# A change to a kernel

A Trainium2 kernel in raw Bass. Each change is traced through the code before it is run; then its result is given, and at the end why.

## The inputs

The reference program's inputs, by name, type and shape:

~~~text
x: float32 [6250, 96]
src: int32 [100000]
dst: int32 [100000]
edge_attr_32: float32 [100000, 32]
edge_weight: float32 [100000]
L0_gnn_mW1: float32 [128, 96]
L0_gnn_mb1: float32 [96]
L0_gnn_mW2: float32 [96, 96]
L0_gnn_mb2: float32 [96]
L0_gnn_gW1: float32 [128, 96]
L0_gnn_gb1: float32 [96]
L0_gnn_gW2: float32 [96, 1]
L0_gnn_gb2: float32 [1]
L0_gnn_uW1: float32 [192, 96]
L0_gnn_ub1: float32 [96]
L0_gnn_uW2: float32 [96, 96]
L0_gnn_ub2: float32 [96]
L0_gnn_ln_g: float32 [96]
L0_gnn_ln_b: float32 [96]
L1_gnn_W: float32 [96, 96]
L1_gnn_b: float32 [96]
~~~

## The kernel

This version passes the check below. Parts that the changes do not touch are left out, as marked.

~~~python
import concourse.bass as bass
from concourse import mybir
from contextlib import ExitStack
P = 128
N, E = 6250, 100000
ND, ED = 96, 32
TG = 8
GE = TG * P
TURNS = -(-E // (2 * GE))
NG = 2 * TURNS
NT = NG * TG
NB = -(-N // P)
NP = NB * P
W = 80
NW = -(-NP // W)
AW = NP + 2 * W
VC = ND + 2
HC = 2 * ND
SLOTS = 8
ROUNDS = NG // SLOTS
LEFT = NG % SLOTS
LAG = 2
LAST = 4
REST = NT - -(-E // P)
WD = 12
HH = -(-NB // 2)
HW = HH * WD
TW = TG * WD
# ... lines 29 to 35 left out
DENSE = [SITES[i] for i in SITE]
KIND = ["B" if (MAKE * d - MAKE) % len(SITE) < MAKE else "P" for d in range(len(SITE))]
NTURN = len(DENSE)
BUILT = [d for d in range(NTURN) if KIND[d] == "B"]
STORED = [d for d in range(NTURN) if KIND[d] == "P"]
# ... lines 41 to 47 stand in the diff
DT0 = len(SITES) * TG
DT = DT0 + NE * TG
CELL_AT = 2
BATCHES = NG - CELL_AT
MADE = (2, 3)
# ... lines 53 to 56 left out
WCH = 26
EPS = 1e-5
ROOT_SEED = float(0x5F3759DF)
def second_pass():
# ... lines 61 to 70 left out
    place = {g: n for n, g in enumerate(order)}
    added = {g: q for q, turn in enumerate(turns) for g in turn}
    parts = []
    for b in [0] + list(range(1, NB, 3)):
        n = 1 if b == 0 else 3
        needs = range(min(2 * (b + n - 1) + 3, NG))
        parts.append((b, n, max(added[g] for g in needs), max(place[g] for g in needs) + 1))
    return turns, place, parts
# ... lines 79 to 82 left out
def gnn_kernel(nc, t, out):
# ... lines 84 to 87 left out
    ds = bass.ds
    x1s_table = nc.dram_tensor("x1s_table", [NP, ND], fp32, kind="Internal").ap()
    x1s_early = nc.dram_tensor("x1s_early", [(DONE_B + 1) * P, ND], fp32, kind="Internal").ap()
    b_table = nc.dram_tensor("b_table", [len(STORED) * P, TG * CELLS], fp32, kind="Internal").ap()
    ctx = ExitStack()
    with ctx:
        def sb(name, shape, dt=fp32):
            return ctx.enter_context(nc.sbuf_tensor(name, shape, dt))
        def sem(name):
            return ctx.enter_context(nc.semaphore(name))
        ident = sb("ident", [P, P])
        before = sb("before", [P, NG])
# ... lines 100 to 136 left out
        wide = sb("wide", [P, NP])
        x_t = wide[0:ND + 1, :]
        x_nat = sb("x_nat", [P, NB, ND])
        x1b = sb("x1b", [P, NB, ND])
        dinv = sb("dinv", [P, NB])
        acc1 = sb("acc1", [VC, AW])
        idx = sb("idx", [P, NT], i32)
        idx_early = sb("idx_early", [P, NE * TG], i32)
        rows = [sb(f"rows{v}", [P, TG, ND]) for v in range(SLOTS)]
        edges_1 = sb("edges_1", [P, 2 * (GE + TG * HC + TG * VC)])
        HID0, VALS0 = 2 * GE, 2 * (GE + TG * HC)
        feat = [edges_1[:, GE * u:GE * (u + 1)] for u in range(2)]
        hid = [edges_1[:, HID0 + TG * HC * u:HID0 + TG * HC * (u + 1)].rearrange("p (k c) -> p k c", k=TG) for u in range(2)]
        vals = [edges_1[:, VALS0 + TG * VC * u:VALS0 + TG * VC * (u + 1)].rearrange("p (k c) -> p k c", k=TG) for u in range(2)]
        unit_b = [a[:, 0:TG * CELLS] for a in (edges_1, wide)]
        hot_place = shared[:, 0:TG * CELLS].rearrange("p (k c) -> p k c", k=2 * TG)
        hot_low = shared[:, TG * CELLS:TG * (CELLS + P)].rearrange("p (k c) -> p k c", k=TG)
        RING = sum(MADE)
        ring_place = shared[:, 0:RING * CELLS].rearrange("p (k c) -> p k c", k=2 * RING)
# ... lines 156 to 162 stand in the diff
        hot = [sb(f"hot{u}", [P, TG, W]) for u in range(2)]
        logit = [sb(f"logit{u}", [P, TG]) for u in range(2)]
        squash = [sb(f"squash{u}", [P, TG]) for u in range(2)]
        prod = sb("prod", [P, TG, ND])
# ... lines 167 to 173 left out
        node8 = shared[0:NG, 4300:4300 + TW].rearrange("p (k j) -> p k j", k=TG)
        node_of = sb("node_of", [TW, NG])
        src_low = sb("src_low", [P, DT])
        cell = sb("cell", [P, DT, 2])
        sum_rows = sb("sum_rows", [TW, ND])
        sum_cols = sb("sum_cols", [ND, TW])
        hot_node = sb("hot_node", [TW, W])
        far_rel = sb("far_rel", [P, TG])
        far_hot = shared[:, 3520:3520 + TG * W].rearrange("p (k w) -> p k w", k=TG)
        agg_t = sb("agg_t", [ND, 3 * P])
        upd_t = sb("upd_t", [ND + 1, 2 * P])
        wsum = sb("wsum", [P, 2 * P])
        h = sb("h", [P, LAST, ND])
        h_g = sb("h_g", [P, LAST, ND])
        h2 = sb("h2", [P, LAST, ND])
# ... lines 189 to 199 stand in the diff
        def psum_pair(name):
            return ctx.enter_context(nc.psum_tensor(name, [P, 2, 512], fp32))
        ps_pair = [psum_pair("ps_xt"), psum_pair("ps_hid")]
        ps_xt = [ps_pair[0][:, k, :] for k in range(2)]
# ... lines 204 to 206 left out
        ps_bt = psum("ps_bt")
        ps_bn = psum("ps_bn")
# ... lines 209 to 240 left out
        s_wsum = sem("s_wsum")
# ... lines 242 to 246 left out
        s_updr = sem("s_updr")
        s_xs = sem("s_xs")
        s_xst = sem("s_xst")
        s_xstc = sem("s_xstc")
        s_xsw = sem("s_xsw")
# ... lines 252 to 291 left out
        def run(eng, step1, step2, end1, usual2, even=None, odd=None, block1_a=None, block1_b=None, close1=None, finish1=None,
                block2_a=None, block2_b=None, close2=None):
            def beside(g):
                lag = even if g % 2 == 0 else odd
                return None if lag is None or g // 2 < lag else g // 2 - lag
            def general(step, first, block_a, block_b, close, finish):
                for v in range(first, SLOTS):
                    step(0, v, False, None)
                with eng.Fori(1, ROUNDS) as k:
                    for v in range(SLOTS):
                        step(k, v, False, None)
                for v in range(LEFT):
                    step(ROUNDS, v, False, None)
                if close is not None:
                    close()
                block_a(0)
                with eng.Fori(1, NB) as b:
                    block_a(b)
                    if block_b is not None:
                        block_b(b - 1)
                if block_b is not None:
                    block_b(NB - 1)
                if finish is not None:
                    finish()
            step1(0, 0, True, None)
            eng.wait_ge(s_steer, 1)
            hard = eng.value_load(steer[0:1, 3 * NG:3 * NG + 1], min_val=0, max_val=NG * NW)
            with eng.If(hard < 1):
                for g in range(1, NG):
                    step1(g // SLOTS, g % SLOTS, True, beside(g))
                end1()
                usual2()
            with eng.Else():
                general(step1, 1, block1_a, block1_b, close1, finish1)
                general(step2, 0, block2_a, block2_b, close2, None)
        def group_rows(k, v):
            last = isinstance(k, int) and SLOTS * k + v == NG - 1
            return 16 * (TG * (k + 1) - (REST if last else 0))
# ... lines 330 to 332 left out
        x1s_view = x1s_table.rearrange("(b p) c -> p b c", p=P)
# ... lines 334 to 342 left out
        def raw_sums(d):
            return ps_pair[stored_at(d) % 2][0:ND, 0, 0:TW]
        WTS = [(w1[:, 0:ND], t["mW1"]), (w1[:, ND:HC], t["gW1"]),
# ... lines 346 to 352 left out
               (w_gcn[:, :], t["W"]), (ln_g[:, :], t["ln_g"]), (ln_b[:, :], t["ln_b"]),
# ... lines 354 to 358 left out
        def _(sp):
            sp.dma_start(idx[:, 0:IDX_FIRST], t["src_t"][:, 0:IDX_FIRST]).then_inc(s_idx[0], 16)
            sp.dma_start(dst_rows[:, :], t["dst_rows"]).then_inc(s_win_in, 16)
            sp.dma_start(feat[0][ND:P, :], edge_view[:, 0, :]).then_inc(s_edge[0], 16)
            for dst, src in WTS[:N_W1]:
                sp.dma_start(dst, src).then_inc(s_w1, 16)
            sp.dma_start(idx[:, IDX_FIRST:NT], t["src_t"][:, IDX_FIRST:NT]).then_inc(s_idx[1], 16)
            sp.dma_start(dst_i[:, :], t["dst_t"]).then_inc(s_dst, 16)
            sp.dma_start(weight[:, :], t["weight_t"]).then_inc(s_dst, 16)
            for dst, src in WTS[N_W1:]:
                sp.dma_start(dst, src).then_inc(s_wts, 16)
            sp.dma_start(feat[1][ND:P, :], edge_view[:, 1, :]).then_inc(s_edge[1], 16)
            sp.dma_start(x_t[:, :], t["x_t"]).then_inc(s_nodes, 16)
            sp.dma_start(x_nat[:, :, :], t["x_nat"].rearrange("(b p) c -> p b c", p=P)).then_inc(s_nodes, 16)
            sp.wait_ge(s_zero, 1)
            sp.dma_start(x1s_early[DONE_B * P:(DONE_B + 1) * P, :], y[:, 0, :]).then_inc(s_zeroed, 16)
            def load(d, h):
                if d < NTURN and KIND[d] == "P":
                    p, half = STORED.index(d), slice(TG * HW * h, TG * HW * (h + 1))
                    sp.dma_start(unit_b[d % 2][:, half], b_table[P * p:P * (p + 1), half]).then_inc(s_loaded[d % 2][h], 16)
            def outputs(q):
                for first, n, ready, _ in PARTS:
                    if ready == q:
                        for m in range(n):
                            sp.wait_ge(s_y, first + m + 1)
                            sp.dma_start(out_view[:, first + m, :], y[:, m, :]).then_inc(s_out, 16)
            def end1():
                for n in range(BATCHES):
                    for i in range(FIRST[n], FIRST[n + 1]):
                        p, k = i // TG, i % TG
# ... lines 389 to 395 stand in the diff
                for i in range(READY):
                    sp.wait_ge(s_stored[i], 16 * (FIRST[BATCHES] // READY))
# ... lines 398 to 406 stand in the diff
                    sp.wait_ge(s_rowsum, q + 1)
                    load(q + 2, 1)
                    outputs(q - 1)
                outputs(NTURN - 1)
            sp.wait_ge(s_steer, 1)
            hard = sp.value_load(steer[0:1, 3 * NG:3 * NG + 1], min_val=0, max_val=NG * NW)
            with sp.If(hard < 1):
                end1()
        @block.gpsimd
        def _(pool):
# ... lines 417 to 422 left out
            def gathers(g, slot, table, rows_sem, n):
                last = g == NG - 1
                for k in range(TG - (REST if last else 0)):
                    nc.gpsimd.indirect_dma_start(
                        out=rows[slot][:, k, :], out_offset=None, in_=table,
# ... lines 428 to 434 left out
            gathers(0, 0, t["x_nat"], s_rows, 0)
            n_const += const(nc.gpsimd.memset(ident[:, :], 0.0))
# ... lines 437 to 439 left out
            n_const += const(nc.gpsimd.iota(win_i[:, :], [[W, NW]], base=0, channel_multiplier=0))
            n_const += const(nc.gpsimd.iota(due_i[:, :], [[0, 1]], base=-P // 2, channel_multiplier=P // 2))
            pool.wait_ge(s_const, n_const)
            n_const += const(nc.gpsimd.affine_select(out=ident[:, :], in_=ident[:, :], compare_op=ALU.not_equal, fill=1.0,
# ... lines 444 to 449 left out
            for g in range(1, NG):
# ... lines 451 to 454 left out
                gathers(g, g % SLOTS, t["x_nat"], s_rows, g % SLOTS)
            pool.wait_ge(s_steer, 1)
            hard = pool.value_load(steer[0:1, 3 * NG:3 * NG + 1], min_val=0, max_val=NG * NW)
            with pool.If(hard < 1):
                pool.wait_ge(s_zeroed, 16)
                pool.wait_ge(s_early, 16 * DONE_B)
                for i in range(NE):
# ... lines 462 to 464 left out
                pool.wait_ge(s_xsw, 16 * NB)
                for i, g in enumerate(GATHERED):
                    if i >= SLOTS:
                        pool.wait_ge(s_acc2, PLACE[GATHERED[i - SLOTS]] + 1)
                    if i >= NE:
                        gathers(g, slot_of(i), x1s_table, s_rows2, i % SLOTS)
            with pool.Else():
                pool.wait_ge(s_xt, NG)
                pool.wait_ge(s_xsw, 16 * NB)
# ... lines 474 to 478 left out
        def _(pe):
            pe.wait_ge(s_const, N_CONST)
            pe.wait_ge(s_spread, 1)
            nc.tensor.matmul(ps_bn[:, 0:3 * NG + 1], ones[0:NG, :], spread[:, :], start=True, stop=True).then_inc(s_bcast, 1)
            pe.wait_ge(s_spread8, 1)
            nc.tensor.matmul(ps_bt[:, 0:DT], ones[0:NG, :], spread8[:, :], start=True, stop=True)
            nc.tensor.transpose(ps_bt[0:TW, DT:DT + NG], flat(node8[:, :, :]), ident[0:NG, 0:NG]).then_inc(s_bcast8, 1)
            def window(g, u, easy, lhs, rws, acc_sem, win_sem, far_hot_sem, far_win_sem):
                wait(pe, acc_sem, g)
                for k in range(TG):
                    mm = nc.tensor.matmul(ps_win[0:rws, 0:W], lhs[:, k, :], hot[u][:, k, :],
                                          start=(k == 0), stop=(k == TG - 1))
                mm.then_inc(win_sem, 1)
                if easy:
                    return
                more = pe.value_load(steer[0:1, ds(NG + g, 1)], min_val=0, max_val=NW - 1)
                with pe.If(more > 0):
                    done = pe.value_load(steer[0:1, ds(2 * NG + g, 1)], min_val=0, max_val=NW * NG)
                    with pe.Fori(1, more + 1) as w:
                        pe.wait_ge(far_hot_sem, done + w)
                        for k in range(TG):
                            mm = nc.tensor.matmul(ps_win[0:rws, 0:W], lhs[:, k, :], far_hot[:, k, :],
                                                  start=(k == 0), stop=(k == TG - 1))
                        mm.then_inc(far_win_sem, 1)
            def window1(g, u, easy):
                pe.wait_ge(s_vals, g + 1)
                window(g, u, easy, vals[u], VC, s_acc, s_win, s_far_hot, s_far_win)
            def transposes(k, v):
# ... lines 507 to 509 left out
                for m in range(TG):
                    mm = nc.tensor.transpose(ps_xt[m // 4][0:ND, P * (m % 4):P * (m % 4 + 1)], rows[v][:, m, :], ident[:, :])
                mm.then_inc(s_xt, 1)
            def step1(k, v, easy, b):
                g, u = SLOTS * k + v, v % 2
# ... lines 515 to 521 stand in the diff
                if building:
                    tile_cells(FIRST[n], 0, n, g)
                for half in range(2):
                    if half == 0:
                        if building and n > 0:
                            pe.wait_ge(s_tile_out, FIRST[n])
                        if isinstance(g, int) and g == 0:
# ... lines 529 to 543 left out
                    late = more or isinstance(g, int) and g >= NG - 2
                    if half == late and not (isinstance(g, int) and g == NG - 1):
# ... lines 546 to 548 left out
                    for also in beside[2 * half:2 * half + 2]:
                        if also is not None:
                            also()
                    if u == 0 and half == 0 and not (isinstance(g, int) and g == 0):
                        window1(g - 2, 0, easy)
                if u == 0 and not (isinstance(g, int) and g == 0):
                    window1(g - 1, 1, easy)
# ... lines 556 to 558 left out
            def tile_cells(i, pair, n, g):
                if i == FIRST[n]:
                    pe.wait_ge(s_tile_hot, n + 1)
                    pe.wait_ge(s_feat, g + 1)
                for m in range(2):
                    mm = nc.tensor.matmul(ps_pair[pair][:, m, 0:HW], ring_low[:, i % RING, :], ring_place[:, 2 * (i % RING) + m, :],
# ... lines 565 to 573 stand in the diff
                    pe.wait_ge(s_wts, WTS_LANDED)
                    pe.wait_ge(s_nodes, 32)
                    pe.wait_ge(s_fill, 1)
                wait(pe, s_xstc, copied)
                nc.tensor.matmul(ps_bt[0:ND, 0:P * n], mw2[:, :], acc1[0:ND + 1, ds(P * b, P * n)],
                                 start=True, stop=True).then_inc(s_agg, n)
            def upd_in(b, n, slot, read):
                pe.wait_ge(s_aggc, b + n)
                nc.tensor.matmul(ps_bt[0:ND, P * n:2 * P * n], uw1x[:, :], x_t[:, ds(P * b, P * n)], start=True, stop=False)
                nc.tensor.matmul(ps_bt[0:ND, P * n:2 * P * n], uw1a[:, :], agg_t[:, 0:P * n],
                                 start=False, stop=True).then_inc(s_upre, n)
                wait(pe, s_updr, read)
                pe.wait_ge(s_wsum, b + n)
                for m in range(n):
                    nc.tensor.matmul(ps_bn[:, VC * (slot + m) + ND:VC * (slot + m) + ND + 1], wsum[ND:VC, P * m:P * (m + 1)],
                                     pick_w[ND:VC, :], start=True, stop=True)
            def upd_out(b, n, slot):
                pe.wait_ge(s_ugelu, b + n)
                for m in range(n):
                    nc.tensor.matmul(ps_bn[:, VC * (slot + m):VC * (slot + m) + ND], upd_t[:, P * m:P * (m + 1)], uw2[:, :],
                                     start=True, stop=True).then_inc(s_upd, 1)
            def block1a(b):
                agg(b, 1, NG, b - 1)
                upd_in(b, 1, 0, b)
                upd_out(b, 1, 0)
# ... lines 599 to 610 left out
            def dense_sums(d, chunks):
                if d == 0 and chunks[0] == 0:
                    pe.wait_ge(s_xs, NB - LAST)
# ... lines 614 to 619 left out
                for c in chunks:
                    if KIND[d] == "P" and c % HH == 0:
                        pe.wait_ge(s_loaded[d % 2][c // HH], 16 * sum(e % 2 == d % 2 for e in STORED if e <= d))
                    if KIND[d] == "B":
                        mm = nc.tensor.matmul(ps_bt[0:TW, 0:ND], unit_b[d % 2][:, TW * c:TW * (c + 1)], x_nat[:, c, :],
                                              start=(c == 0), stop=(c == NB - 1))
                    else:
                        mm = nc.tensor.matmul(raw_sums(d), x_nat[:, c, :],
# ... lines 628 to 630 left out
                if chunks[-1] == NB - 1:
                    mm.then_inc(s_rowsum, 1)
            def close1():
                window1(NG - 2, 0, False)
                window1(NG - 1, 1, False)
# ... lines 636 to 652 stand in the diff
                nc.tensor.transpose(ps_bt[0:ND, 2 * P:3 * P], x_nat[:, b, :] if easy else xs[:, :], ident[:, :]).then_inc(s_xst, 1)
            def step2(k, v, easy, b):
                g, u = SLOTS * k + v, v % 2
                pe.wait_ge(s_rows2[v], group_rows(k, v))
                pe.wait_ge(s_hot2, g + 1)
                window(g, u, easy, rows[v], ND, s_acc2, s_win2[u], s_far_hot2, s_far_win2)
            def block2(b, n=1):
                pe.wait_ge(s_sum2, b + n)
                wait(pe, s_finr, b)
                for m in range(n):
                    nc.tensor.matmul(ps_bn[:, VC * m:VC * m + ND], agg_t[:, P * m:P * (m + 1)], w_gcn[:, :],
# ... lines 664 to 678 left out
            def turn_over(d):
                if KIND[d] == "P":
                    pe.wait_ge(s_raw, STORED.index(d) + 1)
                    wait(pe, s_rowsumc, d)
                    nc.tensor.transpose(ps_bt[0:TW, 0:ND], sum_cols[:, :], ident[0:ND, 0:ND]).then_inc(s_turned, 1)
            def place_sums(d):
# ... lines 685 to 687 left out
                nc.tensor.matmul(ps_win[0:ND, W * col:W * (col + 1)], sum_rows[:, :], hot_node[:, :],
                                 start=True, stop=True).then_inc(s_win3, 1)
            def gathered_sums(i, n, col):
# ... lines 691 to 694 left out
                for k in range(TG):
                    mm = nc.tensor.matmul(ps_win[0:ND, W * col:W * (col + 1)], rows[slot_of(i)][:, k, :], hot[i % 2][:, k, :],
# ... lines 697 to 708 left out
            def early_sums(e):
# ... lines 710 to 712 left out
                for c in range(LATE_B):
                    mm = nc.tensor.matmul(ps_bt[0:TW, ND * e:ND * (e + 1)], early_b[e % 2][:, TW * c:TW * (c + 1)],
                                          x_nat[:, DONE_B + c, :], start=(c == 0), stop=(c == LATE_B - 1))
                mm.then_inc(s_early_sums, 1)
            def early_placed():
                pe.wait_ge(s_early_rows, 1)
                pe.wait_ge(s_early_node, 1)
                for e in range(NE):
                    nc.tensor.matmul(ps_win[0:ND, W * (e + 1):W * (e + 2)], early_rows[:, e, :], early_node[:, e, :],
                                     start=True, stop=True)
            def early_part():
                early_cells(0)
                early_cells(1)
                for e in range(NE):
                    early_sums(e)
                    if e + 2 < NE:
# ... lines 729 to 734 left out
            def usual2():
                for q, turn in enumerate(TURNS2):
# ... lines 737 to 742 left out
                    elif q == 0:
                        pe.wait_ge(s_xs, NB)
                        dense_sums(0, range(NB - LAST, NB))
# ... lines 746 to 753 left out
                        outputs(q - 1)
                        dense_sums(q, range(SUMS_AFTER, NB))
                        if q == NTURN - 1:
                            gathered_of(turn)
# ... lines 758 to 764 stand in the diff
            def copy_rows(g, u):
                act.wait_ge(s_xt, g + 1)
                nc.scalar.activation(feat[u][0:ND, :].rearrange("p (m c) -> p m c", m=2), ps_pair[0][0:ND, :, :], ACT.Copy).then_inc(s_feat, 1)
            def step1(k, v, easy, b):
                g, u = SLOTS * k + v, v % 2
                if isinstance(g, int) and g == 0:
                    copy_rows(0, 0)
                wait(act, s_vals, g - 1)
                beside = spaced([] if b is None else [None, lambda: block1b(b)] if u == 0 else
                                [lambda: copy_sums(b, 1), None, lambda: upd_gelu(b, 1)])
                building = easy and g >= CELL_AT
# ... lines 776 to 779 left out
                for half in range(2):
# ... lines 781 to 785 left out
                    late = more or isinstance(g, int) and g >= NG - 2
                    if half == late and not (isinstance(g, int) and g == NG - 1):
                        copy_rows(g + 1, 1 - u)
                    if half == (0 if isinstance(g, int) and g == NG - 1 else u) and not (isinstance(g, int) and g == 0):
                        squash1(g - 1, 1 - u)
                    for also in beside[2 * half:2 * half + 2]:
                        if also is not None:
# ... lines 793 to 795 left out
                if not (isinstance(g, int) and g >= NG - 2):
                    act.dma_start(feat[u][ND:P, :], edge_view[:, ds(g + 2, 1), :].rearrange("p o c -> p (o c)")).then_inc(s_edge[u], 16)
# ... lines 798 to 800 left out
            def copy_sums(b, n):
                wait(act, s_upd, b)
                act.wait_ge(s_agg, b + n)
                nc.scalar.activation(agg_t[:, 0:P * n], ps_bt[0:ND, 0:P * n], ACT.Copy).then_inc(s_aggc, n)
                nc.scalar.activation(wsum[ND:VC, 0:P * n], acc1[ND:VC, ds(P * b, P * n)], ACT.Copy).then_inc(s_wsum, n)
            def upd_gelu(b, n):
                act.wait_ge(s_upre, b + n)
                nc.scalar.activation(upd_t[0:ND, 0:P * n], ps_bt[0:ND, P * n:2 * P * n], ACT.Gelu).then_inc(s_ugelu, n)
            def block1a(b):
                copy_sums(b, 1)
                upd_gelu(b, 1)
            def tile_copy(i, pair):
                act.wait_ge(s_tile_cells, i + 1)
                wait(act, s_stored[i % READY], 16 * (i // READY))
                nc.scalar.activation(ready_b[i % READY].rearrange("p (m x) -> p m x", m=2),
                                     ps_pair[pair][:, :, 0:HW], ACT.Copy).then_inc(s_tile_out, 1)
            def cells2(d, k):
                act.wait_ge(s_cells, TG * BUILT.index(d) + k + 1)
                nc.scalar.activation(unit_b[d % 2].rearrange("p (h c k j) -> p h c k j", h=2, k=TG, j=WD)[:, :, :, k, :],
                                     ps_pair[pair_of(d, k)][:, :, 0:HW].rearrange("p h (c j) -> p h c j", j=WD),
                                     ACT.Copy).then_inc(s_cellc, 1)
            def close1():
                squash1(NG - 1, 1)
            def end1():
                squash1(NG - 1, 1)
                copy_sums(NB - 2, 2)
# ... lines 827 to 838 stand in the diff
                act.dma_start(x1s_view[:, ds(b, 1), :], x_nat[:, ds(b, 1), :] if easy else xs[:, :].rearrange("p (o c) -> p o c", o=1)).then_inc(s_xsw, 16)
                act.wait_ge(s_xst, b + 1)
                nc.scalar.activation(acc1[0:ND, ds(P * b, P)], ps_bt[0:ND, 2 * P:3 * P], ACT.Copy).then_inc(s_xstc, 1)
            def step2(k, v, easy, b):
                pass
            def block2(b, added, n=1):
                act.wait_ge(s_acc2, added)
                wait(act, s_fin, b)
                nc.scalar.activation(agg_t[:, 0:P * n], acc1[0:ND, ds(P * b, P * n)], ACT.Copy).then_inc(s_sum2, n)
            def block2b(b):
                b = at(act, b)
                act.wait_ge(s_y, b + 1)
                act.dma_start(out_view[:, ds(b, 1), :], y[:, 0:1, :]).then_inc(s_out, 16)
# ... lines 852 to 855 left out
            def rows_done(d):
# ... lines 857 to 861 left out
                nc.scalar.activation(sum_rows[:, :], ps_bt[0:TW, 0:ND], ACT.Copy).then_inc(s_rowsumc, 1)
# ... lines 863 to 865 left out
            def dense2(d):
# ... lines 867 to 876 left out
                else:
# ... lines 878 to 881 left out
                    nc.scalar.activation(sum_cols[:, :], raw_sums(d), ACT.Copy).then_inc(s_raw, 1)
            def early_part():
                for e in range(NE):
                    act.wait_ge(s_early_cells, 2 * e + 2)
                    wait(act, s_early_sums, e - 1)
                    for m in range(2):
                        half = ps_pair[e % 2][:, m, 0:TG // 2 * LATE_C].rearrange("p (k c j) -> p c k j", k=TG // 2, j=WD)
                        made = early_b[e % 2].rearrange("p (c m k j) -> p c m k j", m=2, k=TG // 2, j=WD)[:, :, m, :, :]
                        done = nc.scalar.activation(made, half, ACT.Copy)
                    done.then_inc(s_early_out, 1)
                act.wait_ge(s_early_sums, NE)
                nc.scalar.activation(early_rows, ps_bt[0:TW, 0:NE * ND].rearrange("p (e c) -> p e c", e=NE), ACT.Copy).then_inc(s_early_rows, 1)
            def usual2():
                for q in range(NTURN):
                    dense2(q)
                    if q == FIRST_BUILT:
# ... lines 898 to 904 stand in the diff
        def _(dve):
            nc.vector.memset(b1_split[:, :, :], 0.0)
            nc.vector.memset(rin[:, :], 1.0)
            nc.vector.memset(chosen[:, :], 0.0)
# ... lines 909 to 932 left out
            link(nc.vector.tensor_tensor(chosen[:, :], chosen[:, :], ident[0:NG, 0:NG], ALU.mult))
# ... lines 934 to 939 left out
            nc.vector.tensor_scalar(spread[:, 0:NG], ident[0:NG, 0:NG], lo[:, :], None, ALU.mult)
            nc.vector.tensor_scalar(spread[:, NG:2 * NG], ident[0:NG, 0:NG], extra[:, :], None, ALU.mult)
# ... lines 942 to 950 left out
            for m, r in enumerate(STARTS):
                nc.vector.tensor_tensor(at_sites(spread8)[:, :, m, :],
                                        own(ident[0:NG, 0:NG])[:, :, r:r + 1].to_broadcast([NG, rows_of, TG]),
                                        lo8[:, :].rearrange("p (o k) -> p o k", o=1).to_broadcast([NG, rows_of, TG]), ALU.mult)
            for e, g in enumerate(EARLY):
                nc.vector.tensor_scalar(of_early(spread8, e), lo8[:, :], ident[0:NG, g:g + 1], None, ALU.mult)
# ... lines 957 to 960 left out
            nc.vector.tensor_copy(steer[0:1, :], ps_bn[0:1, 0:3 * NG + 1])
            link(nc.vector.tensor_copy(lo_all[:, :], ps_bn[:, 0:NG]))
# ... lines 963 to 969 left out
            for k in range(3):
                link(nc.vector.tensor_copy(b1_hi[:, :, :], rest[:, :, :]))
                link(nc.vector.tensor_scalar(b1_part[:, :, :], b1_hi[:, :, :], ident[0:3, k:k + 1], None, ALU.mult))
# ... lines 973 to 979 left out
            nc.vector.memset(step[:, 0:1], 0.0).then_inc(s_bias, 1)
# ... lines 981 to 983 left out
            nc.vector.memset(step[:, 1:2], 0.0).then_inc(s_steer, 1)
# ... lines 985 to 1011 left out
            nc.vector.tensor_scalar(cell[:, DT0:DT, 1:2], cell[:, DT0:DT, 0:1], float(-DONE_B * WD), None, ALU.add).then_inc(s_bcast8, 1)
            def over_window(ap):
                return ap.rearrange("p (k o) -> p k o", o=1).to_broadcast([P, TG, W])
            def one_hot(place, rel):
                return nc.vector.tensor_tensor(
                    place[:, :, :], over_window(rel),
                    places_ps[:, 0:W].rearrange("p (o w) -> p o w", o=1).to_broadcast([P, TG, W]), ALU.is_equal)
            def weigh_hot(place, g, easy):
                if easy:
                    by = weight_ps[:, TG * (g % WCH):TG * (g % WCH + 1)]
                else:
                    by = weight[:, ds(TG * g, TG)]
                return nc.vector.tensor_tensor(place[:, :, :], place[:, :, :], over_window(by), ALU.mult)
            def take_window(acc, rws, g, u, easy, win_sem, win_count, acc_sem, far_hot_sem, far_win_sem, weigh):
                first_node = dve.value_load(steer[0:1, ds(g, 1)], min_val=0, max_val=NP - 1)
                nc.vector.drain()
                dve.wait_ge(win_sem, win_count)
                added = nc.vector.tensor_tensor(acc[0:rws, ds(first_node, W)], acc[0:rws, ds(first_node, W)],
                                                ps_win[0:rws, 0:W], ALU.add)
                if easy:
                    added.then_inc(acc_sem, 1)
                    return
                more = dve.value_load(steer[0:1, ds(NG + g, 1)], min_val=0, max_val=NW - 1)
                with dve.If(more > 0):
                    done = dve.value_load(steer[0:1, ds(2 * NG + g, 1)], min_val=0, max_val=NW * NG)
                    with dve.Fori(1, more + 1) as w:
                        nc.vector.drain()
                        nc.vector.tensor_scalar(far_rel[:, :], dst_rel[:, ds(TG * g, TG)], win_off[:, ds(w, 1)], None,
# ... lines 1040 to 1048 left out
                        node = nc.s_assert_within(dve.snap(first_node + w * W), 0, AW - W)
                        nc.vector.tensor_tensor(acc[0:rws, ds(node, W)], acc[0:rws, ds(node, W)],
                                                ps_win[0:rws, 0:W], ALU.add)
                nc.vector.drain()
                nc.vector.memset(far_rel[:, 0:1], 0.0).then_inc(acc_sem, 1)
            def rsqrt(n):
                v, r, s = rin[:, 0:n], root[:, 0:n], step[:, 0:n]
# ... lines 1056 to 1067 left out
            def window1(g, u, easy):
                take_window(acc1, VC, g, u, easy, s_win, g + 1, s_acc, s_far_hot, s_far_win, False)
# ... lines 1070 to 1076 left out
            def step1(k, v, easy, b):
                g, u = SLOTS * k + v, v % 2
                if u == 0 and not (isinstance(g, int) and g == 0):
                    gate1(g - 1, 1)
                if not (isinstance(g, int) and g < 2):
                    window1(g - 2, u, easy)
                one_hot(hot[u], dst_rel[:, ds(TG * g, TG)])
                nc.vector.tensor_tensor(vals[u][:, :, ND + 1:VC], column(weight[:, ds(TG * g, TG)]),
# ... lines 1085 to 1092 stand in the diff
                nc.vector.tensor_tensor(prod[:, :, :], hid[u][:, :, ND:HC],
                                        gw2_ps.rearrange("p (o c) -> p o c", o=1).to_broadcast([P, TG, ND]), ALU.mult)
                nc.vector.drain()
                nc.vector.tensor_reduce(logit[u][:, :], prod[:, :, :], AX, ALU.add).then_inc(s_logit, 1)
                if easy and CELL_AT < g + 2 < NG:
                    tile_hots(g + 2 - CELL_AT)
            def hots(d, ks, low, place):
# ... lines 1100 to 1105 left out
                return nc.vector.tensor_tensor(place, cells.to_broadcast(shape),
# ... lines 1107 to 1121 left out
            def early_nodes():
                for e, g in enumerate(EARLY):
                    last = nc.vector.tensor_scalar(early_node[:, e, :], places_ps[0:TW, 0:W], node_of[:, g:g + 1], None, ALU.is_equal)
                last.then_inc(s_early_node, 1)
            def tile_hots(n):
# ... lines 1127 to 1129 left out
                for p in range(tiles[0] // TG, tiles[-1] // TG + 1):
                    ks = [i % TG for i in tiles if i // TG == p]
                    r = (TG * p + ks[0]) % RING
                    last = hots(STORED[p], ks, ring_low[:, r:r + len(ks), :], ring_place[:, 2 * r:2 * (r + len(ks)), :])
                last.then_inc(s_tile_hot, 1)
            def dense2(d, m):
# ... lines 1136 to 1141 left out
                if i == 1:
                    dve.wait_ge(s_early_cells, 2 * NE)
                hots(d, ks, hot_low[:, ks[0]:ks[-1] + 1, :], hot_place[:, 2 * ks[0]:2 * ks[-1] + 2, :]).then_inc(s_hot_d, 1)
            def close1(easy=False):
                gate1(NG - 1, 1)
# ... lines 1147 to 1153 stand in the diff
                for m in range(n_b):
                    nc.vector.bn_stats(stats[:, n_a + m, :], h2[:, m, :])
                if n_a:
                    these = ds(firsts[0], n_a)
# ... lines 1158 to 1164 stand in the diff
                                            ALU.max).then_inc(s_updr, n_a)
                    nc.vector.tensor_tensor(x1b[:, these, :], x_nat[:, these, :],
                                            ln_b[:, :].rearrange("p (o c) -> p o c", o=1).to_broadcast([P, n_a, ND]), ALU.add)
                nc.vector.drain()
                for m in range(n_a):
                    nc.vector.bn_stats(stats[:, m, :], h[:, m, :])
                nc.vector.drain()
                for m in range(n):
                    nc.vector.bn_aggr(mv[:, m, :], stats[:, m, :])
                nc.vector.drain()
                nc.vector.tensor_scalar(column(rin[:, 0:n]), mv[:, 0:n, 1:2], EPS, None, ALU.add)
                for m in range(n_a):
# ... lines 1177 to 1182 stand in the diff
                    if not easy:
                        wait(dve, s_xst, b)
                        wait(dve, s_xsw, 16 * b)
                    nc.vector.tensor_scalar(row(x_nat, b) if easy else xs[:, :], h2_c[:, m, :], root_b, dinv[:, ds(b, 1)], ALU.mult,
                                            ALU.mult).then_inc(s_xs, 1)
                for m, b in enumerate(seconds):
# ... lines 1189 to 1194 stand in the diff
            def block1a(b, easy=True):
                block1([b], [] if isinstance(b, int) and b == 0 else [b - 1], easy)
            def finish1():
                block1([], [NB - 1], False)
            def end1():
# ... lines 1200 to 1206 stand in the diff
                if isinstance(g, int) and g == 0:
                    dve.wait_ge(s_xstc, NB)
                    dve.wait_ge(s_zeroed, 16)
                one_hot(hot[u], dst_rel[:, ds(TG * g, TG)])
                nc.vector.drain()
                weigh_hot(hot[u], g, False).then_inc(s_hot2, 1)
                if not (isinstance(g, int) and g == 0):
                    take_window(acc1, ND, g - 1, 1 - u, easy, s_win2[1 - u], SLOTS // 2 * k + v // 2 + u, s_acc2, s_far_hot2, s_far_win2, True)
            def close2(easy=False):
                take_window(acc1, ND, NG - 1, 1, easy, s_win2[1], TURNS, s_acc2, s_far_hot2, s_far_win2, True)
            def node2(d):
                nc.vector.tensor_scalar(hot_node[:, :], places_ps[0:TW, 0:W], node_of[:, DENSE[d]:DENSE[d] + 1], None,
                                        ALU.is_equal).then_inc(s_hot_n, 1)
            def gathered2(i, g):
                if i == 0 or g // WCH != GATHERED[i - 1] // WCH:
                    nc.vector.drain()
                    these = weight[:, TG * WCH * (g // WCH):min(NT, TG * WCH * (g // WCH + 1))]
                    nc.vector.tensor_copy(weight_ps[:, 0:these.shape[1]], these)
# ... lines 1225 to 1229 left out
            def usual2():
                dve.wait_ge(s_zeroed, 16)
                for q, turn in enumerate(TURNS2):
                    node2(q)
                    if q == 0:
                        dense2(FIRST_BUILT, 1)
                        for e in range(NE):
# ... lines 1237 to 1250 left out
                    if q == FIRST_BUILT:
                        dve.wait_ge(s_win3, PLACE[turn[-1]] + 1)
                        for e, g in enumerate(EARLY):
                            node = first_node(g)
                            nc.vector.drain()
                            nc.vector.tensor_tensor(acc1[0:ND, ds(node, W)], acc1[0:ND, ds(node, W)],
                                                    ps_win[0:ND, W * (e + 1):W * (e + 2)], ALU.add)
                    nc.vector.drain()
                    for col, g in enumerate(turn):
                        if col:
                            nc.vector.drain()
                        else:
                            if q == 0:
                                dve.wait_ge(s_xstc, NB)
                            dve.wait_ge(s_win3, PLACE[turn[-1]] + 1)
                        node = nodes[col]
                        nc.vector.tensor_tensor(acc1[0:ND, ds(node, W)], acc1[0:ND, ds(node, W)], ps_win[0:ND, W * col:W * (col + 1)],
# ... lines 1268 to 1271 left out
            def block2(blocks):
                n = len(blocks)
                nc.vector.drain()
                for m, b in enumerate(blocks):
                    if m == 0:
                        dve.wait_ge(s_fin, blocks[-1] + 1)
                    nc.vector.scalar_tensor_tensor(h[:, m, :], ps_bn[:, VC * m:VC * m + ND], dinv[:, ds(b, 1)],
                                                   x1b[:, ds(b, 1), :].rearrange("p o c -> p (o c)"),
# ... lines 1280 to 1336 left out
~~~

## The check

Each version is built for the chip and then run in the instruction-level simulator with its race detector on. The run must end, and the outputs must be finite and agree with the reference within bounds. A version can fail by a data race, a semaphore race, a deadlock, NaN or inf, wrong values, a read of memory that it has not written, or a refusal by the build. The simulator fills memory that was never written with NaN and refuses most reads of bytes that still belong to an earlier tile.

## Change 1, to the kernel above

~~~diff
--- before.py
+++ after.py
@@ -41,7 +41,7 @@
 FIRST_BUILT = BUILT[0]
 EARLY = (1, 4, 6, 7)
 NE = len(EARLY)
-DONE_B = 43
+DONE_B = 41
 LATE_B = NB - DONE_B
 LATE_C = LATE_B * WD
 GATHERED = list(EARLY) + [g for g in range(NG) if g not in DENSE and g not in EARLY]
@@ -156,7 +156,8 @@
         ring_low = shared[:, RING * CELLS:RING * (CELLS + P)].rearrange("p (k c) -> p k c", k=RING)
         early_place = shared[:, 0:TG * LATE_C].rearrange("p (k c) -> p k c", k=TG)
         SPARE = TG * CELLS
-        early_b = [wide[:, SPARE + LATE_B * TW * i:SPARE + LATE_B * TW * (i + 1)] for i in range(2)]
+        BESIDE = SPARE + NE * (ND + W)
+        early_b = [edges_1[:, BESIDE:BESIDE + LATE_B * TW], wide[:, SPARE:SPARE + LATE_B * TW]]
         early_rows = edges_1[0:TW, SPARE:SPARE + NE * ND].rearrange("p (e c) -> p e c", e=NE)
         early_node = edges_1[0:TW, SPARE + NE * ND:SPARE + NE * (ND + W)].rearrange("p (e w) -> p e w", e=NE)
         ready_b = [shared[:, RING * (CELLS + P) + CELLS * i:RING * (CELLS + P) + CELLS * (i + 1)] for i in range(READY)]
@@ -189,11 +190,11 @@
         h2_c = sb("h2_c", [P, LAST, ND])
         xs = sb("xs", [P, ND])
         y = sb("y", [P, 3, ND])
-        stats = sb("stats", [P, LAST + 1, 6])
-        mv = sb("mv", [P, LAST + 1, 2])
-        rin = sb("rin", [P, 2 * LAST + 1])
-        root = sb("root", [P, 2 * LAST + 1])
-        step = sb("step", [P, 2 * LAST + 1])
+        stats = sb("stats", [P, LAST + 2, 6])
+        mv = sb("mv", [P, LAST + 2, 2])
+        rin = sb("rin", [P, 2 * LAST + 2])
+        root = sb("root", [P, 2 * LAST + 2])
+        step = sb("step", [P, 2 * LAST + 2])
         deg = sb("deg", [P, LAST])
         def psum(name):
             return ctx.enter_context(nc.psum_tensor(name, [P, 512], fp32))
@@ -389,7 +390,7 @@
                         sp.wait_ge(s_tile_out, i + 1)
                         sp.dma_start(b_table[P * p:P * (p + 1), :].rearrange("p (h k x) -> p h k x", h=2, k=TG)[:, :, k, :],
                                      ready_b[i % READY].rearrange("p (h x) -> p h x", h=2)).then_inc(s_stored[i % READY], 16)
-                    b = n // 2 - LAG - 1
+                    b = n // 2 - LAG - 5
                     if n % 2 == 0 and 0 <= b < DONE_B:
                         sp.wait_ge(s_xs, b + 1)
                         sp.dma_start(x1s_early[P * b:P * (b + 1), :], x_nat[:, b, :]).then_inc(s_early, 16)
@@ -398,9 +399,9 @@
                 sp.wait_ge(s_win, NG)
                 load(0, 0)
                 load(0, 1)
-                for m in range(1, LAST, 2):
-                    sp.wait_ge(s_xs, NB - LAST + m + 1)
-                    sp.dma_start(x1s_view[:, NB - LAST + m, :], x_nat[:, NB - LAST + m, :]).then_inc(s_xsw, 16)
+                for b in range(NB - 2 * LAST + 1, NB, 2):
+                    sp.wait_ge(s_xs, b + 1)
+                    sp.dma_start(x1s_view[:, b, :], x_nat[:, b, :]).then_inc(s_xsw, 16)
                 for q in range(NTURN):
                     sp.wait_ge(s_rowhalf, q + 1)
                     load(q + 2, 0)
@@ -515,7 +516,7 @@
                 if isinstance(g, int) and g == 0:
                     transposes(0, 0)
                 beside = spaced([] if b is None else [None, lambda: block1b(b)] if u == 0 else
-                                [lambda: agg(b, 1, 2 * b + 3, b - 2), None, lambda: upd_in(b, 1, *place(b)), lambda: upd_out(b, 1, place(b)[0])])
+                                [lambda: agg(b, 1, 2 * b + 3, b - LAST - 1), None, lambda: upd_in(b, 1, *place(b)), lambda: upd_out(b, 1, place(b)[0])])
                 building = easy and g >= CELL_AT
                 n = g - CELL_AT if building else None
                 more = building and FIRST[n + 1] - FIRST[n] == 3
@@ -565,9 +566,7 @@
                                           start=True, stop=True)
                 mm.then_inc(s_tile_cells, 1)
             def place(b):
-                if isinstance(b, int) and b > NB - LAST:
-                    return b - (NB - LAST), NB - LAST
-                return 0, b
+                return (b - (NB - LAST)) % LAST, min(b - 1 + b % 2, NB - LAST)
             def agg(b, n, added, copied):
                 pe.wait_ge(s_acc, added)
                 if isinstance(b, int) and b == 0:
@@ -636,17 +635,19 @@
             def end1():
                 window1(NG - 2, 0, True)
                 window1(NG - 1, 1, True)
-                agg(NB - 2, 2, NG, NB - LAST - 1)
+                agg(NB - 2, 2, NG, NB - 2 * LAST)
                 upd_in(NB - 2, 2, *place(NB - 2))
                 upd_out(NB - 2, 2, place(NB - 2)[0])
                 for k in range(TG // 2):
                     cells2(FIRST_BUILT, k)
-                block1b(NB - LAST - 1)
+                turned_blocks(NB - 2 * LAST)
                 dense_sums(0, range(0, NB - LAST))
-                pe.wait_ge(s_xstc, NB - LAST)
-                pe.wait_ge(s_xs, NB)
+                turned_blocks(NB - LAST)
+            def turned_blocks(b):
+                pe.wait_ge(s_xstc, b)
+                pe.wait_ge(s_xs, b + LAST)
                 for m in range(LAST):
-                    nc.tensor.transpose(ps_bt[0:ND, P * m:P * (m + 1)], x_nat[:, NB - LAST + m, :], ident[:, :]).then_inc(s_xst, 1)
+                    nc.tensor.transpose(ps_bt[0:ND, P * m:P * (m + 1)], x_nat[:, b + m, :], ident[:, :]).then_inc(s_xst, 1)
             def block1b(b, easy=True):
                 wait(pe, s_xstc, b)
                 pe.wait_ge(s_xs, b + 1)
@@ -758,7 +759,7 @@
                 turn_over(NTURN - 1)
                 place_sums(NTURN - 1)
                 outputs(NTURN - 1)
-            run(pe, step1, step2, end1, usual2, even=LAG + 3, odd=LAG, block1_a=block1a, block1_b=lambda b: block1b(b, False),
+            run(pe, step1, step2, end1, usual2, even=LAG + 6, odd=LAG, block1_a=block1a, block1_b=lambda b: block1b(b, False),
                 close1=close1, block2_a=block2)
         @block.scalar
         def _(act):
@@ -827,12 +828,12 @@
                 upd_gelu(NB - 2, 2)
                 for k in range(TG // 2):
                     cells2(FIRST_BUILT, k)
-                block1b(NB - LAST - 1)
-                for m in range(0, LAST, 2):
-                    act.wait_ge(s_xs, NB - LAST + m + 1)
-                    act.dma_start(x1s_view[:, NB - LAST + m, :], x_nat[:, NB - LAST + m, :]).then_inc(s_xsw, 16)
-                act.wait_ge(s_xst, NB)
-                nc.scalar.activation(acc1[0:ND, P * (NB - LAST):P * NB], ps_bt[0:ND, 0:P * LAST], ACT.Copy).then_inc(s_xstc, LAST)
+                for b in (NB - 2 * LAST, NB - LAST):
+                    for m in range(0, LAST, 2):
+                        act.wait_ge(s_xs, b + m + 1)
+                        act.dma_start(x1s_view[:, b + m, :], x_nat[:, b + m, :]).then_inc(s_xsw, 16)
+                    act.wait_ge(s_xst, b + LAST)
+                    nc.scalar.activation(acc1[0:ND, P * b:P * (b + LAST)], ps_bt[0:ND, 0:P * LAST], ACT.Copy).then_inc(s_xstc, LAST)
             def block1b(b, easy=True):
                 b = at(act, b)
                 act.wait_ge(s_xs, b + 1)
@@ -898,7 +899,7 @@
                         early_part()
                 turned(NTURN - 1)
                 outputs(NTURN - 1)
-            run(act, step1, step2, end1, usual2, even=LAG + 3, odd=LAG, block1_a=block1a, block1_b=lambda b: block1b(b, False),
+            run(act, step1, step2, end1, usual2, even=LAG + 6, odd=LAG, block1_a=block1a, block1_b=lambda b: block1b(b, False),
                 close1=close1, block2_a=lambda b: block2(b, NG), block2_b=block2b)
             act.wait_ge(s_out, 16 * NB)
         @block.vector
@@ -1085,8 +1086,8 @@
                                         column(places_ps[:, 0:1]).to_broadcast([P, TG, 1]), ALU.add)
                 if u == 1:
                     gate1(g - 1, 0)
-                if b is not None and not (isinstance(b, int) and b == NB - LAST):
-                    block1a(b)
+                if b is not None:
+                    pair1(b)
                 if easy and g + 1 == CELL_AT:
                     tile_hots(0)
                 dve.wait_ge(s_gelu, 2 * g + 2)
@@ -1147,7 +1148,16 @@
                 window1(NG - 2, 0, easy)
                 window1(NG - 1, 1, easy)
             def block1(firsts, seconds, easy=True):
-                row = lambda a, b: a[:, ds(b, 1), :].rearrange("p o c -> p (o c)")
+                block1_sums(firsts, seconds, easy)
+                block1_rows(firsts, seconds, easy)
+            def pair1(b):
+                if b == 0:
+                    block1([0], [])
+                elif b % 2 == 0:
+                    block1_sums([b - 1, b], [0] if b == 2 else [b - 3, b - 2], True)
+                elif b > 1:
+                    block1_rows([b - 2, b - 1], [0] if b == 3 else [b - 4, b - 3], True)
+            def block1_sums(firsts, seconds, easy):
                 n_a, n_b = len(firsts), len(seconds)
                 n = n_a + n_b
                 nc.vector.drain()
@@ -1158,7 +1168,8 @@
                     if isinstance(firsts[0], int) and firsts[0] == 0:
                         dve.wait_ge(s_nodes, 32)
                     dve.wait_ge(s_upd, firsts[-1] + 1)
-                    sums = ps_bn[:, 0:VC * n_a].rearrange("p (m c) -> p m c", c=VC)
+                    slot = (firsts[0] - (NB - LAST)) % LAST if easy else 0
+                    sums = ps_bn[:, VC * slot:VC * (slot + n_a)].rearrange("p (m c) -> p m c", c=VC)
                     nc.vector.tensor_tensor(h[:, 0:n_a, :], x_nat[:, these, :], sums[:, :, 0:ND], ALU.add)
                     nc.vector.tensor_scalar(column(deg[:, 0:n_a]), sums[:, :, ND:ND + 1], 1.0, 0.0, ALU.add, ALU.is_gt)
                     nc.vector.tensor_scalar(column(rin[:, n:n + n_a]), sums[:, :, ND:ND + 1], 1.0, 1e-30, ALU.add,
@@ -1177,6 +1188,9 @@
                     nc.vector.scalar_tensor_tensor(h_g[:, m, :], h[:, m, :], mv[:, m, 0:1], ln_g[:, :], ALU.subtract, ALU.mult)
                 for m in range(n_b):
                     nc.vector.tensor_scalar(h2_c[:, m, :], h2[:, m, :], mv[:, n_a + m, 0:1], None, ALU.subtract)
+            def block1_rows(firsts, seconds, easy):
+                row = lambda a, b: a[:, ds(b, 1), :].rearrange("p o c -> p (o c)")
+                n_a, n = len(firsts), len(firsts) + len(seconds)
                 rsqrt(n + n_a)
                 for m, b in enumerate(seconds):
                     root_b = root[:, n_a + m:n_a + m + 1]
@@ -1189,6 +1203,7 @@
                     root_b = root[:, n_a + m:n_a + m + 1]
                     nc.vector.scalar_tensor_tensor(row(x1b, b), h2_c[:, m, :], root_b, b_gcn[:, :], ALU.mult, ALU.add)
                 if n_a:
+                    these = ds(firsts[0], n_a)
                     nc.vector.tensor_tensor(dinv[:, these], root[:, n:n + n_a], deg[:, 0:n_a], ALU.mult)
                 for m, b in enumerate(firsts):
                     nc.vector.scalar_tensor_tensor(h2[:, m, :], h_g[:, m, :], root[:, m:m + 1], row(x1b, b), ALU.mult, ALU.add)
@@ -1200,7 +1215,7 @@
                 close1(True)
                 dense2(FIRST_BUILT, 0)
                 last = list(range(NB - LAST, NB))
-                block1(last, [NB - LAST - 1])
+                block1(last, [NB - LAST - 2, NB - LAST - 1])
                 block1([], last)
             def step2(k, v, easy, b):
                 g, u = SLOTS * k + v, v % 2
~~~

### Trace

1. The hunks in order.
 - DONE_B goes 43 to 41, so LATE_B is 8 and LATE_C is 96.
 - `early_b` splits over `edges_1` and `wide`; BESIDE is new.
 - `stats`, `mv`, `rin`, `root`, `step` grow by one column group.
 - SP stores early blocks at `n // 2 - LAG - 5`, and its final stores cover four blocks instead of two.
 - PE `agg` waits on s_xstc b-5; `place` rotates slots in `ps_bn`; the tail becomes `turned_blocks` twice; `even` is LAG+6 on PE and ACT.
 - ACT's tail handles two groups of four blocks.
 - DVE: `pair1`, `block1_sums` and `block1_rows` replace `block1a` in the easy path, with seconds [43, 44] at the end.

2. Sizes. NG=98, NB=49, TW=96, HW=300. `unit_b` spans 2·25·8·12 = 4800 columns, so CELLS=600 and SPARE=4800. `edges_1` has 2·(1024+1536+784)=6688 columns. BESIDE = 4800+4·176 = 5504, and early_b[0] is 5504:6272, inside. early_node ends at 5504, so they touch without overlap. early_b[1] is wide[4800:5568] of 6272. The ACT PSUM read is 4·96=384 columns, within one bank. 8·96=768 matches `(c m k j)` with m=2, k=4, j=12, c=8. SBUF growth is 44 bytes per partition.

3. Does early_b[0] hit live data? It overlaps vals[0] (5120:5904) and vals[1] (5904:6688). Their last reader is PE `window1(97)` in end1. ACT writes early_b only after `act.wait_ge(s_early_cells, 2 * e + 2)`, and PE makes early cells later than end1. For e=2 the rewrite waits s_early_sums 1. The loads of unit_b[0] stop at 4800. Ordered.

4. early_place grows from 576 to 768 columns of `shared`, past entry k=0 of hot_place (600) into k=1. The guard before the DVE's early hots is in left-out lines (1107-1121, 1237-1250). Whether it waits for more than the first cell of FIRST_BUILT is not visible, so this stays a small residual.

5. Lag arithmetic. PE/ACT odd steps: g=2b+5, b from 0 to 46. Even steps: g=2b+16, b from 0 (g=16) to 40 (g=96). The DVE's `run` call is left out; the removed exclusion of b == 45 points to a last b of 45, thus a lag of three and g=2b+6 or 2b+7.

6. pair1 by hand. b=0: block1([0],[]). b=1: nothing. b=2: sums([1,2],[0]). b=3: rows([1,2],[0]), s_xs=1. b=4: sums([3,4],[1,2]); b=5: rows of those, s_xs=3. b=44: sums([43,44],[41,42]); b=45: rows, s_xs=43. end1: block1(45..48, [43,44]) gives 45, then block1([], last) gives 49. Every block appears once as first and once as second.

7. State across the split. h2[0:2] is written in rows and read by the next sums. h_g, h2_c, rin, mv and deg are written in sums and consumed by the following rows, with no other block call between. Widest case: n_a=4, n_b=2, so stats and mv use 6 and rin uses 10, equal to the new sizes. h2_c has 4 entries. `row` moved to rows and sums has no use of it; `these` is redefined where rows needs it. Does the split lose a drain? The code between only adds DVE work, sums opens with `nc.vector.drain()`, and the rsqrt body, left out, takes rin where it took it before. The h_g and x1b readers come after rsqrt as before.

8. PSUM slots. place: b=0 gives (3,-1); 1 (0,1); 2 (1,1); 3 (2,3); 4 (3,3); 43 (2,43); 44 (3,43); 45 (0,45); 46 (1,45); 47 (2,45). A target of -1 goes through `wait`, which `wait(act, s_vals, g - 1)` also feeds -1 at g=0. DVE slot: firsts[0]=1 gives 0, 3 gives 2, 43 gives 2, 0 gives 3, 45 gives 0 with four slots. All agree. Slot 3 ends at column 392.

9. Can PE write ps_bn while DVE reads it? The Trainium skill's PSUM page makes any such overlap in one bank and quadrant a collision, disjoint columns included. s_updr goes 1, 3, 5, ..., 45. At b=3 PE waits for 3, the read of pair (1,2). At b=4 it needs no more, because DVE reads (3,4) only after s_upd 5, which upd_out(4) posts. At 46 and 47-48 the next DVE read waits for s_upd 49. Closed by `wait(pe, s_updr, read)` and `dve.wait_ge(s_upd, firsts[-1] + 1)`. At b=3 PE (g=11) needs DVE step b=2 (g=10 or 11), which needs only PE g=9: no cycle.

10. ps_bt. Before agg(b) at g=2b+5 the last block1b was b-6, so s_xstc b-5 is exactly all copies. end1: NB-2·LAST=41, blocks 0..40 copied. The agg copy and gelu finish before upd_out passes s_ugelu, so turned_blocks(41), which fills 0:512, is free. It waits s_xstc 41 and s_xs 45. turned_blocks(45) waits s_xstc 45, after ACT's bulk copy. dense_sums(0) is of kind P if MAKE is at most half of the sites (it is loaded by `load(0, 0)`), and then writes ps_pair; as a B unit it would use ps_bt. MAKE is left out. But the first FIRST_BUILT cells are made in end1 before unit 0's sums run, and ps_pair is named by raw_sums for unit 0; `load(0, 0)` with unit_b[0] supports P.

11. s_xs deadlines. Odd b is released at DVE g at most 2b+15, even b at most 2b+13; PE and ACT need it at 2b+16. SP: n=2b+14, which is g=2b+16; the last n=94 gives b=40. So 41 stores meet `pool.wait_ge(s_early, 16 * DONE_B)`. The late blocks 41..48 are the eight of early_sums.

12. Tail stores. ACT: 41, 43, 45, 47. SP: 42, 44, 46, 48. With 41 loop stores that is 49, matching `16 * NB`. ACT needs s_xst 45 from PE, PE needs s_xs 45 from DVE, DVE needs s_upd 49, given by upd_out before cells2; DVE's dense2(FIRST_BUILT, 0) precedes block1. No cycle. acc1[41..44] is overwritten after close1 and after agg of those blocks, and DVE's second-pass adds wait s_xstc NB.

13. General path: `slot ... if easy else 0` agrees with PE's `upd_in(b, 1, 0, b)`, provided DVE's left-out call passes easy False, as its extra xs waits require.

14. Weighing. Counts, slots and sizes all close. The riskiest visible access is DVE's paired read of ps_bn beside PE's next slot, closed by s_updr. What remains is the unseen guard for early_place and unit 0's kind. The forecast is a pass, with a race as the likeliest alternative.

Verdict before the run: it passes the check (chance of passing: 80 in 100).

### Result

The version passed the check.

## Why change 1 passed

A near version failed with a data race:

~~~text
PsumBankConflict: PSUM bank conflict (core 0): PE WRITE(ps_bn) and the earlier DVE READ(ps_bn) both use PSUM bank 7, partitions 0-31, and nothing orders them: the earlier instruction is DVE instruction #180 and engine PE is only synchronized with DVE instructions through #175.
Prior Instruction I-21847 : DVE TensorScalarPtr out=[dt.float32@rin_set+1:[[10, 128], [1, 1]]] in=[dt.float32@ps_bn_set+390:[[512, 128], [1, 1]], 1, 0.000000000000000000000000000001] op0=AluOpType.add reverse0=False op1=AluOpType.max reverse1=False apply_transpose=False is_tensor_scalar_addr=False is_scalar_tensor_tensor=False is_tensor_tensor_scan=False negate_second_output=False  update:S[s_updr]++1
[cut]
~~~

From that version to this one:

~~~diff
--- before.py
+++ after.py
@@ -566,6 +566,6 @@
                                           start=True, stop=True)
                 mm.then_inc(s_tile_cells, 1)
-            def place(b, n=1):
-                return (b - (NB - LAST)) % LAST, b + n - LAST
+            def place(b):
+                return (b - (NB - LAST)) % LAST, min(b - 1 + b % 2, NB - LAST)
             def agg(b, n, added, copied):
                 pe.wait_ge(s_acc, added)
@@ -637,5 +637,5 @@
                 window1(NG - 1, 1, True)
                 agg(NB - 2, 2, NG, NB - 2 * LAST)
-                upd_in(NB - 2, 2, *place(NB - 2, 2))
+                upd_in(NB - 2, 2, *place(NB - 2))
                 upd_out(NB - 2, 2, place(NB - 2)[0])
                 for k in range(TG // 2):
~~~

PE fills `ps_bn` a block at a time while DVE now empties it in pairs. Slots rotate over four column groups, but all lie in one PSUM bank. The deciding rule, in the message and on the Trainium skill's PSUM page, is that a PE write and a DVE read of one bank and quadrant need an order even at disjoint columns.

The order is `wait(pe, s_updr, read)`, with `min(b - 1 + b % 2, NB - LAST)` as `read`. Block 1 waits for 1, blocks 3 and 4 for 3, blocks 43 and 44 for 43, block 45 and the closing pair for 45: each time every pair already read. A later DVE read is held by `dve.wait_ge(s_upd, firsts[-1] + 1)` until the pair is written.

The near version waited for `b + n - LAST`, which protects only reuse of the same slot. Block 1 then asked for -2. The message shows the consequence: DVE #180 reads `ps_bn` column 390 into `rin` column 1, which is block 0 in slot 3 (98·3+96), and increments `s_updr`. PE was ordered only through #175. The PE instruction is cut off; it is likely block 1's write into slot 0. With `read` equal to 1, PE waits for exactly that increment.

On a chip. No chip run of this version is shown, and a pass in the simulator leaves that open.

The trace in hindsight. The forecast was right. Step 9 decided it: it named the shared bank, the `s_updr` waits and the `s_upd` wait, though it worked from block 3 and not block 1, where the near version failed.

Step 4, "past entry k=0 of hot_place (600) into k=1", holds only when k counts tiles: the view's own entries are 300 columns wide, and `dense2` gives each tile two of them, 600 columns. Step 7 lists "mv" among what "the following rows" consume: the printed `block1_rows` never reads it. Step 9, "which needs only PE g=9": before `pair1` at g=10, DVE runs `window1(g - 2, u, easy)`, which waits for window 8, and PE issues that window in its own step 10. Step 10 still comes before PE's wait at g=11, so there is no cycle there.

Steps 4, 5, 10 and 13 leaned on left-out lines for the `early_place` guard, DVE's lag, unit 0's kind and the general path. The pass settles the guard and unit 0's order for the simulator; it does not print the values.

To carry over. When a consumer starts draining PSUM in groups and the slots rotate, recompute the producer's wait for every read of the bank, not for reuse of its own slot; start with the first blocks, where a slot-reuse count is zero or negative.
